# A change to a kernel

A Trainium2 kernel in raw Bass. Each change is traced through the code before it is run; then its result is given, and at the end why.

## The inputs

From the reference program:

~~~python
kernel_name = 'mk_early_fusion_embed_d1_tok_img256_r4_73974f'
~~~

The reference program's inputs, by name, type and shape:

~~~text
x: float32 [64, 64, 64, 3]
x_txt: int32 [64, 77]
L0_tok_fc0_w: float32 [3, 32]
L0_tok_fc0_b: float32 [32]
L0_tok_ln0_g: float32 [32]
L0_tok_ln0_b: float32 [32]
L0_tok_w1r: float32 [4, 32, 32, 12, 12]
L0_tok_w1i: float32 [4, 32, 32, 12, 12]
L0_tok_w2r: float32 [4, 32, 32, 12, 12]
L0_tok_w2i: float32 [4, 32, 32, 12, 12]
L0_tok_conv_w: float32 [4, 32, 32]
L0_tok_conv_b: float32 [4, 32]
L0_tok_ln_g: float32 [4, 32]
L0_tok_ln_b: float32 [4, 32]
L0_tok_fc1_w: float32 [32, 128]
L0_tok_fc1_b: float32 [128]
L0_tok_fc2_w: float32 [128, 64]
L0_tok_fc2_b: float32 [64]
L0_tok_fc3_w: float32 [64, 1]
L0_tok_fc3_b: float32 [1]
L0_txt_token_emb: float32 [8000, 64]
L0_txt_instr_emb: float32 [1024, 64]
L0_txt_arg_emb: float32 [1024, 64]
L0_txt_gamma: float32 [64]
L0_txt_beta: float32 [64]
L0_attn_W_qkv: float32 [192, 64]
L0_attn_W_proj: float32 [64, 64]
L0_attn_b_proj: float32 [64]
L0_attn_temperature: float32 [1]
L0_ffn_route_id: int32 [64]
L0_ffn_Wi: float32 [128, 64]
L0_ffn_bi: float32 [128]
L0_ffn_Wr: float32 [2, 16, 128, 128]
L0_ffn_br: float32 [2, 16, 128]
L0_ffn_Ws: float32 [2, 1, 128, 128]
L0_ffn_bs: float32 [2, 1, 128]
L0_ffn_Wo: float32 [64, 128]
L0_ffn_bo: float32 [64]
~~~

## The kernel

This version passes the check below. Parts that the changes do not touch are left out, as marked.

~~~python
import numpy as np
import concourse.bass as bass
from concourse import mybir
from contextlib import ExitStack, nullcontext
F32 = mybir.dt.float32
I32 = mybir.dt.int32
ALU = mybir.AluOpType
ACT = mybir.ActivationFunctionType
AX = mybir.AxisListType
IMGS, Y, X, C = 64, 64, 64, 32
PAIRS = IMGS // 2
KX, KYH = 12, 12
KY = 2 * KYH
MODES = KYH * KX
LAYERS = 4
CH = C // 2
STEM = 0
# ... lines 18 to 20 left out
TXT = 77
# ... lines 22 to 26 left out
def at_least(eng, sem, value):
    if isinstance(value, int) and value <= 0:
        return
    eng.wait_ge(sem, value)
def waits_apart(eng, passed):
    eng.sem_inc(passed, 1)
def couple(step, i, per, pairs=2):
# ... lines 34 to 36 left out
def each_step(eng, step, drain, per):
    couple(step, 0, per)
    couple(step, 1, per)
    with eng.Fori(2, COUPLES - 1) as i:
        couple(step, i, per)
    couple(step, COUPLES - 1, per)
    couple(step, COUPLES, per, drain)
def behind(i, p, j, lag, per):
    n, j = divmod(per * p + j - lag, per)
    i, p = i + n // 2, n % 2
    if isinstance(i, int) and not 0 <= i < COUPLES:
        return None
    return i, p, j
def token_network(nc, t, tokens):
    with ExitStack() as ctx:
        def sb(name, shape, dt=F32):
            return ctx.enter_context(nc.sbuf_tensor(name, shape, dt))
        def sem(name):
            return ctx.enter_context(nc.semaphore(name))
# ... lines 56 to 60 left out
        ho = [sb(f"ho{h}", [128, 8, 128]) for h in range(2)]
# ... lines 62 to 72 left out
        sums, root, inv, step = ([sb(f"{n}{h}", [128, 2, 16]) for h in range(2)] for n in ("sums", "root", "inv", "step"))
# ... lines 74 to 111 left out
        stem_gb = sb("stem_gb", [128, 4])
# ... lines 113 to 124 left out
        PAD = 64
        add = [a1[:, b, 0:PAD + TXT] for b in range(2)]
# ... lines 127 to 133 left out
        ps = ctx.enter_context(nc.psum_tensor("ps", [128, 8, 512], F32))
        def is_last(s):
            return isinstance(s, int) and s == LAYERS
        def main_ps(s, h, u):
            return ps[:, u if is_last(s) else 2 * h + u, :]
        def quad_ps(h):
            return ps[:, 0, 128 * h:128 * h + 128]
        def channel_ps(q):
            return ps[:, 1 + q, 0:256]
        t_mid, t_last = ps[:, 4, :], ps[:, 2, :]
        z_mid, z_last = [ps[:, 5 + c, :] for c in range(2)], [ps[:, 6 + c, 0:128] for c in range(2)]
        x_ps = ps[:, 6, 0:2 * MODES]
        a_ps = ps[:, 7, 0:8 * TRIG * 2]
        hx_ps = ps[:, 5, 0:256]
        xs_ps = ps[:, 6:8, 0:MODES]
        ax_ps, xk_ps = ps[:, 7, MODES:MODES + XCH * TRIG * 2], ps[:, 7, 512 - MODES:512]
        f1_ps, f2_ps, f3_ps = ps[:, 4:8, :], ps[:, 4:6, :], ps[:, 3, :]
# ... lines 151 to 175 left out
        t_ready = sem("t_ready")
        hc_ready = sem("hc_ready")
# ... lines 178 to 185 left out
        x_ready = sem("x_ready")
# ... lines 187 to 190 left out
        h_out = [sem(f"h_out{h}") for h in range(2)]
# ... lines 192 to 213 left out
        loads = [(wgram, t["fc0g"]), (pick, t["pick"]), (f0x, t["fc0x"]), (cb, t["conv_b"]), (cw, t["conv_w"]), (gbx, t["gbx"]), (lnp, t["lnp"]), (stem_gb, t["stem_gb"]),
# ... lines 215 to 223 left out
        def where(i, p, h, lag):
            c = behind(i, p, h, lag, 2)
            return c and (2 * c[0] + c[1], c[2])
# ... lines 227 to 254 left out
        def _(sp):
# ... lines 256 to 282 left out
            def store_h(s, g, h):
                sp.wait_ge(hc_ready, 4 * rank(s, g) + 2 * h + 2)
                waits_apart(sp, passed)
                sp.dma_start(h_half(g, h), ho[h][:].rearrange("p a n -> p (a n)")).then_inc(h_out[h], 16)
# ... lines 287 to 289 left out
            def stem_step(i, p, h):
                g = 2 * i + p
                if behind(i, p, h, 0, 2):
                    if p == 0 and h == 0:
                        load_w(0, i)
                    if h == 1 and (nxt := behind(i, p, 0, -4, 2)):
# ... lines 296 to 298 left out
                if h == 0 and not (isinstance(i, int) and g == 0) and behind(i, p, h, 0, 2) and (nxt := behind(i, p, h, -2, 2)):
# ... lines 300 to 302 left out
                if c := where(i, p, h, 3):
                    store_h(0, *c)
            each_step(sp, stem_step, 2, 2)
# ... lines 306 to 308 left out
            def between(s, final):
                for h in range(2):
                    sp.wait_ge(h_out[h], 16 * PAIRS * s)
# ... lines 312 to 322 left out
            def layer_pass(s):
                between(s, False)
                def step(i, p, h):
                    g = 2 * i + p
                    if p == 0 and h == 0 and behind(i, p, h, 0, 2):
                        load_w(s, i)
                    if nxt := where(i, p, h, -2):
# ... lines 330 to 332 left out
                    if h == 1 and behind(i, p, h, 0, 2) and (nxt := where(i, p, 0, -4)):
# ... lines 334 to 336 left out
                    if h == 0:
                        for lag in (3, 2):
                            if c := where(i, p, h, lag):
                                store_h(s, *c)
                each_step(sp, step, 2, 2)
            def last_pass(s):
                between(s, True)
                def step(i, p, h):
                    g = 2 * i + p
                    if behind(i, p, h, 0, 2) and (nxt := where(i, p, h, -4)):
# ... lines 347 to 353 left out
                    if h == 0 and (c := behind(i, p, 1, 4, 2)):
# ... lines 355 to 370 left out
                each_step(sp, step, 2, 2)
# ... lines 372 to 378 left out
        def _(pe):
            pe.wait_ge(const_in, NCONST)
            pe.wait_ge(consts_ready, CONSTS)
            def keep_awake(bank, columns, count):
                for _ in range(count):
                    if columns > 128:
                        moving = ident[:].unsqueeze(1).to_broadcast([128, columns // 128, 128])
                    else:
                        moving = ident[:, 0:columns]
                    nc.tensor.matmul(bank[:, 0:columns], ident[:], moving, start=True, stop=True)
# ... lines 389 to 434 left out
            def i1(s, g, first, end):
                if first == 0:
                    pe.wait_ge(gt_ready, rank(s, g) - PAIRS + 1)
                    pe.wait_ge(x_ready, PAIRS * s if isinstance(g, int) and g < 3 else rank(s, g) - 2)
# ... lines 439 to 452 left out
            def turn(s, b, g, h, k):
                n = 4 * rank(s, g) + 2 * h
                pe.wait_ge(hp_ready, n + 2)
                pe.wait_ge(hc_ready, n + k)
# ... lines 457 to 459 left out
                last.then_inc(t_ready, 1)
            def turn_last(g, h, k):
                n = 4 * rank(LAYERS, g) + 2 * h
                pe.wait_ge(norm_ready, n + 2)
                pe.wait_ge(hc_ready, n + k)
# ... lines 465 to 467 left out
                last.then_inc(t_ready, 1)
# ... lines 469 to 477 left out
                                                    hp[b][:, u, 8 * j + k].rearrange("p v r -> p (v r)"),
                                                    d1[:, a].rearrange("p x s -> p (x s)"),
                                                    start=True, stop=True, tile_position=(0, row))
                last.then_inc(a_psr, 1)
            def f2(s, b, g, m):
                if m == 0:
                    pe.wait_ge(a_ready, 4 * rank(s, g) + 4)
                    at_least(pe, x_ready, rank(s, g))
                for a in range(6):
                    for c in range(2):
                        o = KY * (6 * m + a)
                        last = nc.tensor.matmul(x_ps[64 * c:64 * c + 64, o:o + KY],
                                                asb[b][:, KX * m + 2 * a + c].rearrange("y c s -> y (c s)"),
                                                cy[:], start=True, stop=True, tile_position=(0, 64 * c))
                if m == 1:
                    last.then_inc(x_psr, 1)
            def turn_x(b, g, h):
                pe.wait_ge(norm_ready, 4 * g + 2 * h + 2)
                at_least(pe, hx_ready, 2 * g + h)
                for r in range(8):
                    q, a = divmod(r, 2)
                    last = nc.tensor.matmul(hx_ps[32 * q:32 * q + 16, 128 * a:128 * a + 128],
                                            hx[b].rearrange("p u k v r -> p (u k v) r")[:, :, 8 * h + r], ident[:],
                                            start=True, stop=True, tile_position=(0, 32 * q))
                last.then_inc(hx_psr, 1)
            def channels_out(g, h):
                pe.wait_ge(hx_ready, 2 * g + h + 1)
                at_least(pe, hc_ready, 4 * g + 2 * h)
                for q in range(4):
                    k = slice(32 * q, 32 * q + 32)
                    last = nc.tensor.matmul(channel_ps(q), f0x[k, 0, :], hxT[h][k], start=True, stop=True, tile_position=(32 * q, 0))
                    if q % 2:
                        last.then_inc(t_ready, 1)
            def f1_x(b, g):
                pe.wait_ge(norm_ready, 4 * g + 4)
                at_least(pe, xk_ready, g)
                for k in range(XCH):
                    for a in range(2):
                        for u in range(2):
                            row = 64 * a + 32 * u
                            last = nc.tensor.matmul(ax_ps[row:row + 32, 2 * TRIG * k:2 * TRIG * k + 2 * TRIG],
                                                    hx[b][:, u, k].rearrange("p v r -> p (v r)"),
                                                    d1[:, a].rearrange("p x s -> p (x s)"),
                                                    start=True, stop=True, tile_position=(0, row))
                last.then_inc(a_psr, 1)
            def f2_x(g):
                pe.wait_ge(a_ready, g + 1)
                at_least(pe, x_ready, g)
                for a in range(6):
                    for m in range(2):
                        for c in range(2):
                            row = 64 * m + 32 * c
                            last = nc.tensor.matmul(xk_ps[row:row + 2 * XCH, KY * a:KY * a + KY],
                                                    asx[:, KX * m + 2 * a + c].rearrange("y k s -> y (k s)"),
                                                    cy[:], start=True, stop=True, tile_position=(0, row))
                last.then_inc(xk_psr, 1)
            def modes_out(g):
                pe.wait_ge(xk_ready, g + 1)
                at_least(pe, x_ready, g)
                pe.wait_ge(a_ready, min(g + 2, PAIRS) if isinstance(g, int) else g + 2)
                for m in range(2):
                    k = slice(64 * m, 64 * m + 32 + 2 * XCH)
                    last = nc.tensor.matmul(xs_ps[:, m, :], f0x[k, 1, :], xk[k], start=True, stop=True, tile_position=(64 * m, 0))
                last.then_inc(x_psr, 1)
            def stem():
# ... lines 543 to 552 stand in the diff
                        f1_x(c[1], 2 * c[0] + c[1])
                    if c := behind(i, p, h, 2, 2):
# ... lines 555 to 563 stand in the diff
                    return nullcontext() if isinstance(g, int) else pe.If(g >= 2)
                def where_next(g):
                    return nullcontext() if isinstance(g, int) else pe.If(g < PAIRS - 1)
                def step(g):
                    edge = isinstance(g, int)
                    here = not edge or g < PAIRS
                    old, older = not edge or 1 <= g <= PAIRS, not edge or g >= 2
                    if here:
                        conv(s, 0, g, 0)
                    drain = edge and g == PAIRS
                    if older:
                        with where_older(g):
                            turn(s, 0, g - 2, 1, 1)
                            f2(s, 0, g - 2, 0)
                    if drain:
                        keep_awake(z_mid[0], 256, 1)
                    if old:
                        turn(s, 0, g - 1, 0, 0)
                    if older:
                        with where_older(g):
                            f2(s, 0, g - 2, 1)
                    if drain:
                        keep_awake(z_mid[0], 256, 1)
                    if old:
                        turn(s, 0, g - 1, 0, 1)
                    if drain:
                        keep_awake(z_mid[0], 512, 1)
                    if here:
                        widen(s, 0, g, 1)
                    if old:
                        f1(s, 0, g - 1, 0)
                    if here:
                        conv(s, 0, g, 1)
                    for j, piece in enumerate(((0, 6), (6, 11), (11, 16))):
                        if here:
                            with where_next(g):
                                i1(s, g + 1, *piece)
                        if drain:
                            keep_awake(z_mid[0], 128, 2)
                        if old and j == 2:
                            turn(s, 0, g - 1, 1, 0)
                        if old:
                            f1(s, 0, g - 1, j + 1)
                    if edge and g == 0:
                        keep_awake(ps[:, 7, :], 512, 3)
                    if edge and g == PAIRS + 1:
                        keep_awake(z_mid[0], 256, 1)
                    if not edge or g < PAIRS - 1:
                        with where_next(g):
                            widen(s, 0, g + 1, 0)
                widen(s, 0, 0, 0)
                step(0)
                with pe.Fori(1, PAIRS) as g:
                    step(g)
                step(PAIRS)
                step(PAIRS + 1)
            def mix(s):
                before = KY // 2 * (s - 1)
                pe.wait_ge(x_ready, PAIRS * s)
                pe.wait_ge(w_cent, COUPLES * s)
                pe.wait_ge(hc_ready, 4 * PAIRS * s)
                waits_apart(pe, passed)
                for e in range(KY // 2):
                    if e >= 4:
# ... lines 628 to 630 left out
                    for a in range(6):
                        for j in range(2):
                            for b in range(2):
                                k, mode = slice(64 * b, 64 * b + 64), KY * a + 2 * e + j
                                last = nc.tensor.matmul(
                                    ps[64 * j:64 * j + 64, 2 * (e % 4) + b, 64 * a:64 * a + 64],
# ... lines 637 to 641 left out
                keep_awake(ps[:, 0, :], 512, 6)
# ... lines 643 to 645 left out
            def fc1_rows(g, h, k):
                n = 4 * g + 2 * h + k
                pe.wait_ge(hc_ready, 4 * PAIRS * LAYERS + n + 1)
                at_least(pe, a2_ready, n)
                pe.wait_ge(zl_ready, batches_before(g, h, k))
                for y in range(4):
                    rows = slice(32 * y, 32 * y + 32)
                    last = nc.tensor.matmul(f1_ps[:, y, :], fc1[rows],
                                            ho[h][rows, 4 * k:4 * k + 4, :].rearrange("c a n -> c (a n)"),
# ... lines 655 to 678 left out
            def last_pass(s):
                def step(i, p, h):
                    g = 2 * i + p
                    heads, c, nxt = where(i, p, h, 2), where(i, p, h, 1), where(i, p, h, -2)
                    for k in range(2):
                        if heads:
                            fc1_rows(*heads, k)
                        if k == 0 and behind(i, p, h, 0, 2):
                            widen(s, p, g, h)
                            conv(s, p, g, h)
                        if k == 1 and (d := where(i, p, h, 3)):
# ... lines 690 to 696 left out
                each_step(pe, step, 2, 2)
# ... lines 698 to 711 left out
        def _(act):
# ... lines 713 to 721 left out
                    dst = sq[u][:, 0:C, :].rearrange("p (v c) n -> p v (c n)", v=2)
                nc.scalar.activation(dst, main_ps(s, h, u).rearrange("p (v n) -> p v n", v=2), ACT.Square
                                     ).then_inc(sq_ready, 1)
            def gelu(s, g, h, u):
                if u == 0 and h == 0:
                    act.wait_ge(a_psr, 4 * rank(s, g))
                if u == 0 and h == 1:
                    act.wait_ge(t_ready, 4 * rank(s, g))
                act.wait_ge(zt_ready, 4 * (rank(s, g) - PAIRS) + 2 * h + u + 1)
                nc.scalar.activation(hp_unit(0, h, u), zt[h][:, u].rearrange("p (n r) -> p n r", r=8), ACT.Gelu
                                     ).then_inc(hp_ready, 1)
            def hc_copy(s, g, h, k):
                if k == 0:
                    at_least(act, h_out[h], 16 * rank(s, g))
                act.wait_ge(t_ready, 4 * rank(s, g) + 2 * h + k + 1)
                dst = ho[h][:, 4 * k:4 * k + 4].rearrange("p a n -> p (a n)")
                if s is STEM:
                    src = ps[:, 1 + 2 * k:3 + 2 * k, 0:256]
                    nc.scalar.activation(dst.rearrange("p (q n) -> p q n", q=2), src, ACT.Identity, bias=stem_gb[:, 1:2], scale=stem_gb[:, 0:1]
                                         ).then_inc(hc_ready, 1)
                else:
                    nc.scalar.copy(dst, t_mid).then_inc(hc_ready, 1)
            def stem_root(g, h):
                act.wait_ge(var_ready, 4 * g + 2 * h + 2)
                nc.scalar.activation(root[h][:], sums[h][:], ACT.Sqrt).then_inc(root_ready, 1)
            def affine(g, h, k):
                act.wait_ge(t_ready, 4 * rank(LAYERS, g) + 2 * h + k + 1)
                nc.scalar.activation(ho[h][:, 4 * k:4 * k + 4].rearrange("p a n -> p (a n)"), t_last, ACT.Identity,
                                     bias=lnp[:, 1:2], scale=lnp[:, 0:1]).then_inc(hc_ready, 1)
            def a_copy(s, b, g, j):
                act.wait_ge(a_psr, 4 * rank(s, g) + j + 1)
                nc.scalar.copy(asb[b][:, :, 8 * j:8 * j + 8, :].rearrange("p x g s -> p g x s"),
                               a_ps.rearrange("p (g x s) -> p g x s", g=8, s=2)).then_inc(a_ready, 1)
            def z_copy(s, g):
                act.wait_ge(z_psr, rank(s, g) - PAIRS + 1)
                nc.scalar.copy(z_part(zb[0], CH, CH), z_mid[1][0:64 + 2 * TRIG].rearrange("k (c e n) -> k c e n", c=CH, e=2)
                               ).then_inc(zb_ready[1], 1)
            def x_copy(s, g):
                act.wait_ge(x_psr, rank(s, g) + 1)
                dst = xsb[:, :, bass.ds(2 * g, 2)]
                if s is STEM:
                    nc.scalar.activation(dst, xs_ps.rearrange("p m k -> p k m"), ACT.Copy, scale=stem_gb[:, 2:3]).then_inc(x_ready, 1)
                else:
                    nc.scalar.copy(dst, x_ps.rearrange("p (m k) -> p k m", m=2)).then_inc(x_ready, 1)
            def coefficients(s, g, n):
                if n == 0:
                    act.wait_ge(gt_in[0], 96 * (rank(s, g) - PAIRS + 1))
                dst, src = gt[0][:, :, :, n, :], gin[:, :, n].rearrange("k m a c -> k c m a")
                if n == 0:
                    nc.scalar.copy(dst, src)
                else:
                    nc.scalar.activation(dst, src, ACT.Copy, scale=side[:]).then_inc(gt_ready, 1)
            def hx_copy(g, h):
                act.wait_ge(hx_psr, 2 * g + h + 1)
                at_least(act, t_ready, 4 * g + 2 * h - 2)
                nc.scalar.copy(hxT[h], hx_ps).then_inc(hx_ready, 1)
            def ax_copy(g):
                act.wait_ge(a_psr, g + 1)
                at_least(act, xk_psr, g)
                nc.scalar.copy(asx.rearrange("p x k s -> p k x s"), ax_ps.rearrange("p (k x s) -> p k x s", k=XCH, s=2)
                               ).then_inc(a_ready, 1)
            def xk_copy(g):
                act.wait_ge(xk_psr, g + 1)
                at_least(act, x_psr, g)
                nc.scalar.copy(xk, xk_ps).then_inc(xk_ready, 1)
# ... lines 787 to 797 stand in the diff
                    if c := where(i, p, h, 2):
# ... lines 799 to 807 stand in the diff
                def even(i, p):
                    here, old, older, nxt = (where(i, p, 0, lag) for lag in (0, 2, 4, -2))
                    if here:
                        square(s, here[0], 0, 0)
                    if older:
                        hc_copy(s, older[0], 1, 1)
                    if here:
                        square(s, here[0], 0, 1)
                    if old:
                        gelu(s, old[0], 1, 0)
                        hc_copy(s, old[0], 0, 0)
                    if here and nxt:
                        coefficients(s, nxt[0], 0)
                    if old:
                        gelu(s, old[0], 1, 1)
                        hc_copy(s, old[0], 0, 1)
                    if older:
                        x_copy(s, older[0])
                    if here and nxt:
                        coefficients(s, nxt[0], 1)
                def odd(i, p):
                    here, old, nxt = (where(i, p, 0, lag) for lag in (0, 2, -2))
                    if old:
                        a_copy(s, 0, old[0], 0)
                    if here:
                        square(s, here[0], 1, 0)
                        square(s, here[0], 1, 1)
                    if old:
                        a_copy(s, 0, old[0], 1)
                        a_copy(s, 0, old[0], 2)
                    if nxt:
                        z_copy(s, nxt[0])
                    if old:
                        hc_copy(s, old[0], 1, 0)
                        a_copy(s, 0, old[0], 3)
                    if here:
                        gelu(s, here[0], 0, 0)
                        gelu(s, here[0], 0, 1)
                each_step(act, lambda i, p, h: odd(i, p) if h else even(i, p), 2, 2)
            def mix(s):
                for e in range(KY // 2):
                    stored(act, s, e)
                    act.wait_ge(mix_ready, KY // 2 * (s - 1) + e + 1)
                    nc.scalar.copy(gs[e % ROWBUFS][:, :, 1], by_group(ps[:, 2 * (e % 4) + 1, 0:KX * C])).then_inc(gs_ready[1], 1)
                    if e > 0:
                        store_rows(act, s, e - 1, 1)
                store_rows(act, s, KY // 2 - 1, 1)
                all_stored(act, s)
                load_rows(act, 0, 0, 1)
            def conv_weights(s):
                act.wait_ge(main_ready, 2 * PAIRS * s)
                nc.scalar.copy(cwl[:], cw[:, bass.ds(s - 1, 1)].rearrange("p a n -> p (a n)")).then_inc(cw_ready, 1)
            def gelu1(g, h, k):
                act.wait_ge(f1_psr, 4 * g + 2 * h + k + 1)
                for u in range(2):
                    nc.scalar.activation(a1[:, 2 * u:2 * u + 2, :], f1_ps[:, 2 * u:2 * u + 2, :], ACT.Gelu, bias=fc1b[:]
                                         ).then_inc(a1_ready, 1)
            def gelu2(g, h, k):
                act.wait_ge(f2_psr, 4 * g + 2 * h + k + 1)
                at_least(act, f3_psr, 2 * g + h - 1)
                nc.scalar.activation(a2h[h][k][:], f2_ps, ACT.Gelu, bias=fc2b[:]).then_inc(a2_ready, 1)
            def last_pass(s):
                def step(i, p, h):
                    heads, c = where(i, p, h, 2), where(i, p, h, 1)
                    for k in range(2):
                        if heads:
                            gelu1(*heads, k)
                        if k == 0 and behind(i, p, h, 0, 2):
# ... lines 876 to 881 left out
                each_step(act, step, 2, 2)
# ... lines 883 to 894 left out
            for h in range(2):
                act.wait_ge(h_out[h], 16 * PAIRS * LAYERS)
            last_pass(LAYERS)
        @block.vector
        def _(dve):
            def text_rows():
# ... lines 901 to 908 left out
                link(*[v.memset(tile, 0.0) for tile in (*add, *top)], v.memset(idx[:], 0), v.memset(tmhalf[:], -0.5))
                dve.wait_ge(txt_in, 48)
                link(v.tensor_scalar(add[0][:, PAD + 1:], state[:, 0:TXT - 1], 5.0, None, ALU.is_equal))
                link(v.tensor_tensor(top[0][:, PAD:], add[0][:, PAD:], pos, ALU.mult))
                b = 0
                for d in (1, 2, 4, 8, 16, 32, 64):
                    link(v.tensor_tensor(add[1 - b][:, PAD:], add[b][:, PAD:], add[b][:, PAD - d:PAD - d + TXT], ALU.add),
# ... lines 916 to 918 left out
                for half in range(2):
                    k, r, w = TH * half, slice(64 * half, 64 * half + 64), TH if half == 0 else TXT - TH
                    for m, src in enumerate((state[r, k:k + w], add[b][r, PAD + k:PAD + k + w], args[r, k:k + w])):
# ... lines 922 to 930 left out
            def text_sum():
                v, wide, link = nc.vector, [128, TH, 64], chained(0)
                dve.wait_ge(gathered, 16 * 3 * TH)
                for rows in (rows1, rows2):
                    link(*[v.tensor_tensor(emb[:, piece], emb[:, piece], tile, ALU.add) for piece, tile in rows])
                link(v.tensor_reduce(tstat[:], emb[:], axis=AX.X, op=ALU.add))
                link(v.tensor_scalar(tstat[:], tstat[:], 1.0 / 64, None, ALU.mult))
                link(v.tensor_tensor(emb[:], emb[:], tstat[:].unsqueeze(2).to_broadcast(wide), ALU.subtract))
            def text_squares():
                v, link = nc.vector, chained(TNORM - 8)
                link(*[v.tensor_tensor(tile, emb[:, piece], emb[:, piece], ALU.mult) for piece, tile in rows1])
                link(*[v.tensor_reduce(tstat[:, piece], tile, axis=AX.X, op=ALU.add) for piece, tile in rows1])
                link(v.tensor_scalar(tstat[:], tstat[:], 1.0 / 64, EPS, ALU.mult, ALU.add))
            def text_end(n):
                v, wide = nc.vector, [128, TH, 64]
                if n == 0:
                    dve.wait_ge(trstd_ready, 1)
                    v.tensor_tensor(emb[:], emb[:], tstat[:].unsqueeze(2).to_broadcast(wide), ALU.mult).then_inc(tnorm, 1)
                if n == 1:
                    dve.wait_ge(tnorm, TNORM - 2)
                    v.tensor_tensor(emb[:], emb[:], txt_gb[:, 0:1, :].to_broadcast(wide), ALU.mult).then_inc(tnorm, 1)
                if n == 2:
                    dve.wait_ge(tnorm, TNORM - 1)
                    v.tensor_tensor(emb[:], emb[:], txt_gb[:, 1:2, :].to_broadcast(wide), ALU.add).then_inc(tnorm, 1)
# ... lines 955 to 962 left out
            for n, (tile, mean, shape) in enumerate(small):
                nc.vector.tensor_reduce(mean, tile, axis=AX.X, op=ALU.add).then_inc(small_step, 1)
                dve.wait_ge(small_step, 2 * n + 1)
                nc.vector.tensor_scalar(mean, mean, 1.0 / C, None, ALU.mult).then_inc(small_step, 1)
# ... lines 967 to 971 left out
            nc.vector.tensor_tensor(gprod[:], wgram[:, 1:1 + XCH], wgram[:, 0:1].to_broadcast([128, XCH, C]), ALU.mult
                                    ).then_inc(small_step, 1)
            dve.wait_ge(small_step, steps + 1)
            nc.vector.tensor_reduce(gram[:], gprod[:], axis=AX.X, op=ALU.add).then_inc(small_step, 1)
            dve.wait_ge(small_step, steps + 2)
            nc.vector.tensor_tensor(gram[:], gram[:], pick[:, 32:32 + XCH], ALU.add).then_inc(small_step, 1)
            dve.wait_ge(small_step, steps + 3)
            wide = [128, 2, XCH, 16]
            nc.vector.tensor_tensor(quad[:], gram[:].unsqueeze(1).unsqueeze(3).to_broadcast(wide),
                                    pick[:, 0:32].rearrange("p (u n) -> p u n", u=2).unsqueeze(2).to_broadcast(wide), ALU.mult
# ... lines 982 to 988 left out
            nc.vector.tensor_scalar(stem_gb[:, 3:4], stem_gb[:, 3:4], float(Y * X), None, ALU.mult).then_inc(consts_ready, 1)
            for gain in (gbx[:, :, 0, :], lnp[:, 0:1], stem_gb[:, 0:1], stem_gb[:, 2:3]):
                nc.vector.tensor_scalar(gain, gain, float(np.sqrt(C)), None, ALU.mult).then_inc(consts_ready, 1)
            nc.vector.memset(ps[:, 4:8, :], 0.0).then_inc(consts_ready, 1)
            dve.wait_ge(consts_ready, CONSTS - 1)
            nc.vector.tensor_scalar(cb[:], cb[:], float(Y * X), None, ALU.mult).then_inc(consts_ready, 1)
            dve.wait_ge(consts_ready, CONSTS)
            def reduce(s, g, h, u):
# ... lines 997 to 1003 left out
                nc.vector.tensor_reduce(dst, src, axis=AX.X, op=ALU.add).then_inc(var_ready, 1)
            def normalise(s, g, h, u):
                n = 4 * rank(s, g) + 2 * h + u
                dve.wait_ge(rstd_ready, n + 1)
                if is_last(s):
                    dve.wait_ge(t_ready, 2 * (2 * rank(s, g) + h) - 2)
# ... lines 1010 to 1015 left out
                nc.vector.tensor_tensor(by_px(zt[h][:, u]), by_px(main_ps(s, h, u)), scale, ALU.mult).then_inc(norm_ready, 1)
            def by_input(tile, h):
                return tile.rearrange("p u k v r -> p u (k v) r")[:, :, :, 8 * h:8 * h + 8]
            def quad_form(i, p, h):
# ... lines 1020 to 1024 left out
                nc.vector.tensor_tensor(prod[h][:].rearrange("p u k (v r) -> p u (k v) r", v=2),
                                        quad_ps(h).rearrange("p (u k r) -> p u k r", u=2, r=8), by_input(xp[p], h), ALU.mult
                                        ).then_inc(prod_ready, 1)
                dve.wait_ge(prod_ready, q + 1)
                at_least(dve, root_ready, q - 1)
                nc.vector.tensor_reduce(sums[h][:], prod[h][:].rearrange("p u k n -> p u n k"), axis=AX.X, op=ALU.add
                                        ).then_inc(var_ready, 1)
                dve.wait_ge(var_ready, 2 * q + 1)
                nc.vector.tensor_scalar(sums[h][:], sums[h][:], C * EPS, None, ALU.max).then_inc(var_ready, 1)
            def stem_scale(g, h):
                q = 2 * g + h
                v = nc.vector
                dve.wait_ge(root_ready, q + 1)
                v.reciprocal(inv[h][:], root[h][:]).then_inc(newton, 1)
                dve.wait_ge(newton, 4 * q + 1)
                v.tensor_tensor(step[h][:], inv[h][:], inv[h][:], ALU.mult).then_inc(newton, 1)
                dve.wait_ge(newton, 4 * q + 2)
                v.scalar_tensor_tensor(step[h][:], step[h][:], -0.5, sums[h][:], ALU.mult, ALU.mult).then_inc(newton, 1)
                dve.wait_ge(newton, 4 * q + 3)
                v.scalar_tensor_tensor(inv[h][:], step[h][:], 1.5, inv[h][:], ALU.add, ALU.mult).then_inc(newton, 1)
            def stem_normalise(i, p, h):
                g = 2 * i + p
                dve.wait_ge(newton, 4 * (2 * g + h) + 4)
                if h == 0:
                    at_least(dve, a_psr, g - 1)
                    at_least(dve, hx_psr, 2 * (g - 1))
                for u in range(2):
                    part = (slice(None), u, slice(None), slice(None), slice(8 * h, 8 * h + 8))
                    nc.vector.tensor_tensor(hx[p][part], xp[p][part],
                                            inv[h][:, u].rearrange("p (v r) -> p v r", v=2).unsqueeze(1)
                                            .to_broadcast([128, XCH, 2, 8]), ALU.mult).then_inc(norm_ready, 1)
            def channels(s, which):
                return gbx[:, bass.ds(s, 1), which, :].rearrange("p a c -> p (a c)")
            def gain(s, g, h, u):
                z = zt[h][:, u].rearrange("p (c n) -> p c n", c=C)
                dve.wait_ge(norm_ready, 4 * rank(s, g) + 2 * h + u + 1)
                nc.vector.tensor_tensor(z, z, channels(s, 0).unsqueeze(2).to_broadcast([128, C, 16]), ALU.mult
                                        ).then_inc(gain_ready, 1)
            def bias(s, g, h, u):
                z = zt[h][:, u].rearrange("p (c n) -> p c n", c=C)
                dve.wait_ge(gain_ready, 4 * rank(s, g) + 2 * h + u + 1)
                nc.vector.tensor_tensor(z, z, channels(s, 1).unsqueeze(2).to_broadcast([128, C, 16]), ALU.add
                                        ).then_inc(zt_ready, 1)
            def z_copy(s, g):
                dve.wait_ge(z_psr, rank(s, g) - PAIRS + 1)
                nc.vector.tensor_copy(z_part(zb[0], 0, CH), z_mid[0][0:64 + 2 * TRIG].rearrange("k (c e n) -> k c e n", c=CH, e=2)
                                      ).then_inc(zb_ready[0], 1)
            def z_copy_last(b, g, h, e):
                dve.wait_ge(zl_psr, 4 * g + 2 * h + e + 1)
                for c in range(2):
                    nc.vector.tensor_copy(z_part_last(zb[b], CH * c + 8 * h + 4 * e, 4),
                                          z_last[c][0:64 + 2 * TRIG].rearrange("k (c n r) -> k c n r", c=4, r=8)
                                          ).then_inc(zl_ready, 1)
            def coefficients(b, g):
                dve.wait_ge(gt_in[b], 48 * (g - b) + 96 + 96 * (LAYERS - 1) * PAIRS * (1 - b))
                for n in range(2):
                    dst, src = gt[b][:, :, :, n, :], gin[:, :, n].rearrange("k m a c -> k c m a")
                    if n == 0:
                        nc.vector.tensor_copy(dst, src)
                    else:
                        nc.vector.tensor_scalar(dst, src, side[:], None, ALU.mult).then_inc(gt_ready, 1)
            def w_sum(s, i):
                dve.wait_ge(w_in, 16 * (COUPLES * s + i + 1))
                if not (isinstance(i, int) and i == 0 and s is STEM):
# ... lines 1089 to 1100 stand in the diff
                        stem_normalise(*old)
                    if p == 0 and h == 1 and here:
                        w_sum(STEM, i)
                for i in range(2):
                    couple(step, i, 2)
                text_rows()
                with dve.Fori(2, COUPLES) as i:
                    couple(step, i, 2)
                couple(step, COUPLES, 2, 3)
            def layer(s):
                def even(i, p):
                    here, old = where(i, p, 0, 0), where(i, p, 0, 1)
                    if old:
                        normalise(s, *old, 0)
                        gain(s, *old, 0)
                        bias(s, *old, 0)
                    if here:
                        reduce(s, *here, 0)
                    if old:
                        normalise(s, *old, 1)
                        gain(s, *old, 1)
                        bias(s, *old, 1)
                    if here:
                        reduce(s, *here, 1)
                def odd(i, p):
                    here, old = where(i, p, 1, 0), where(i, p, 1, 1)
                    if old:
                        normalise(s, *old, 0)
                        gain(s, *old, 0)
                        bias(s, *old, 0)
                    if here:
                        reduce(s, *here, 0)
                    if old:
                        normalise(s, *old, 1)
                    if here:
                        reduce(s, *here, 1)
                    if old:
                        gain(s, *old, 1)
                    if nxt := where(i, p, 0, -2):
                        z_copy(s, nxt[0])
                    if old:
                        bias(s, *old, 1)
                    if here and p == 0:
                        w_sum(s, i)
                each_step(dve, lambda i, p, h: odd(i, p) if h else even(i, p), 2, 2)
            def last_pass(s):
                def step(i, p, h):
                    c, nxt = where(i, p, h, 1), where(i, p, h, -2)
                    if c:
                        normalise(s, *c, 0)
                        normalise(s, *c, 1)
                    if behind(i, p, h, 0, 2):
                        reduce(s, 2 * i + p, h, 0)
                    if nxt:
                        z_copy_last(1 - p, *nxt, 0)
                    if behind(i, p, h, 0, 2):
                        reduce(s, 2 * i + p, h, 1)
                    if h == 1 and (soon := where(i, p, 0, -4)):
                        coefficients(p, soon[0])
                    if d := where(i, p, h, 3):
                        out_copy(*d, 1 - p if h else p)
                    if nxt:
                        z_copy_last(1 - p, *nxt, 1)
                    if isinstance(i, int) and i == 1 and p == 0:
# ... lines 1165 to 1167 left out
                each_step(dve, step, 2, 2)
            def out_copy(g, h, b):
# ... lines 1170 to 1172 left out
                nc.vector.tensor_scalar(hst[b][:, 512 * h:512 * h + 512], f3_ps, fc3b[:], None, ALU.add).then_inc(hst_ready, 1)
            def mix(s):
                for e in range(KY // 2):
                    stored(dve, s, e)
                    dve.wait_ge(mix_ready, KY // 2 * (s - 1) + e + 1)
                    copy = nc.vector.tensor_copy(gs[e % ROWBUFS][:, :, 0], by_group(ps[:, 2 * (e % 4), 0:KX * C]))
                    if e == 0:
# ... lines 1180 to 1182 left out
                        copy = nc.vector.tensor_tensor(dc, dc, cb[:, bass.ds(s - 1, 1), :]
                                                       .rearrange("p a (g c) -> p (a g) c", g=2), ALU.add)
                    copy.then_inc(gs_ready[0], 1)
            stem()
            dve.wait_ge(x_ready, PAIRS)
            nc.vector.tensor_scalar(xsb[:, 0, :], xsb[:, 0, :], stem_gb[:, 3:4], None, ALU.add).then_inc(dc_ready, 1)
# ... lines 1189 to 1204 left out
        def _(pool):
# ... lines 1206 to 1211 left out
            def w_centre(s, i):
                k = COUPLES * s + i
                chunk = wsb[:, bass.ds(i * WCH, WCH)]
                if s is STEM and isinstance(i, int) and i == 0:
# ... lines 1216 to 1218 left out
                nc.gpsimd.tensor_scalar(wmean[:], wmean[:], 1.0 / C, None, ALU.mult).then_inc(w_sub, 1)
# ... lines 1220 to 1224 left out
                nc.gpsimd.tensor_tensor(chunk[:, :, 0, :], chunk[:, :, 0, :], sgn[:].unsqueeze(2).to_broadcast([128, WCH, C]),
                                        ALU.mult).then_inc(w_cent, 1)
            def run_pass(s, final=False):
                def step(i, p, h):
                    if behind(i, p, h, 0, 2):
# ... lines 1230 to 1233 left out
                each_step(pool, step, 0, 2)
            def stem():
                paced = 4 * (COUPLES - 2)
                for i in range(COUPLES):
                    for j in range(4):
                        if j == 1:
                            w_centre(STEM, i)
# ... lines 1241 to 1270 left out
def attention_and_experts(nc, t, tokens, out):
    with ExitStack() as ctx:
        def sb(name, shape, dt=F32):
            return ctx.enter_context(nc.sbuf_tensor(name, shape, dt))
        def sem(name):
            return ctx.enter_context(nc.semaphore(name))
# ... lines 1277 to 1323 left out
        ps = ctx.enter_context(nc.psum_tensor("pst", [128, 8, 512], F32))
        s_ps = ps[:, 0:2, 0:4 * KEYS]
        p_ps = ps[0:KEYS, 2:4, :]
        o_ps = ps[:, 4, 0:3 * HEADS * (HD + 1)]
        fr_ps = [ps[:, 5, :], ps[:, 6, :]]
        ff_ps = ps[:, 7, :]
# ... lines 1330 to 1381 left out
        def at(i, p, b, lag):
            return behind(i, p, b, lag, 3)
# ... lines 1384 to 1386 left out
        def _(sp):
# ... lines 1388 to 1415 left out
            each_step(sp, step, 3, 3)
# ... lines 1417 to 1419 left out
        def _(pe):
# ... lines 1421 to 1554 left out
            each_step(pe, step, 2, 3)
        @block.scalar
        def _(act):
# ... lines 1558 to 1630 left out
            each_step(act, step, 2, 3)
        @block.vector
        def _(dve):
# ... lines 1634 to 1645 left out
            nc.vector.tensor_scalar(hmask[:], hmask[:], temp[:], None, ALU.mult).then_inc(t_setup, 1)
            def norm(x, n, sq, st, mu, va, chain, base, va_ready, g, free):
                wide = [128, 3, 64]
                nc.vector.tensor_reduce(st[:], x[:], axis=AX.X, op=ALU.add).then_inc(chain, 1)
                dve.wait_ge(chain, base + 4 * g + 1)
                nc.vector.tensor_scalar(mu[:], st[:], 1.0 / 64, None, ALU.mult).then_inc(chain, 1)
# ... lines 1652 to 1655 left out
                nc.vector.tensor_tensor(sq[:], n[:], n[:], ALU.mult).then_inc(chain, 1)
                dve.wait_ge(chain, base + 4 * g + 4)
                nc.vector.tensor_reduce(va[:], sq[:], axis=AX.X, op=ALU.add).then_inc(va_ready, 1)
            def norm_end(n, rs, rs_ready, n_ready, g):
                dve.wait_ge(rs_ready, 2 * g + 2)
                nc.vector.tensor_tensor(n[:], n[:], rs[:].unsqueeze(2).to_broadcast([128, 3, 64]), ALU.mult).then_inc(n_ready, 1)
# ... lines 1662 to 1668 left out
            def with_mask(i, p, b):
# ... lines 1670 to 1673 left out
                nc.vector.tensor_tensor(tile[:].rearrange("p (a h) k -> p a h k", a=2),
                                        s_ps.rearrange("p a (h k) -> p a h k", h=4),
                                        mask[:, b, :].unsqueeze(1).unsqueeze(1).to_broadcast([128, 2, 4, KEYS]),
                                        ALU.add).then_inc(sm_ready, 1)
# ... lines 1678 to 1683 left out
            def o_norm(i, p):
# ... lines 1685 to 1690 left out
                nc.vector.tensor_tensor(osb[:].rearrange("p b (h d) -> p (b h) d", h=HEADS),
                                        sums[:, :, 0:HD], rden[:].unsqueeze(2).to_broadcast([128, 3 * HEADS, HD]),
                                        ALU.mult).then_inc(osb_ready, 1)
            def residual(i, p):
# ... lines 1695 to 1698 left out
                nc.vector.tensor_tensor(h1[p][:], fr_ps[0][:, 0:192].rearrange("p (b d) -> p b d", b=3), xr[p][:], ALU.add
# ... lines 1700 to 1703 left out
            def weights(i, p):
                g = num(i, p)
                at_least(dve, y_psr, g - 1)
                for m in range(2):
                    e = dve.value_load(route[0:1, bass.ds(4 * i + 2 * p + m, 1)], min_val=0, max_val=EXPERTS - 1)
                    last = nc.vector.tensor_tensor(wc[p][:, :, m, :], wr[:, :, bass.ds(e, 1), :].rearrange("p l a n -> p l (a n)"),
                                                   ws[:], ALU.add)
                last.then_inc(wc_ready, 1)
            def final(i, p):
# ... lines 1713 to 1716 left out
                nc.vector.tensor_tensor(fin[p][:], ff_ps[:, 0:192].rearrange("p (b d) -> p b d", b=3), h1b[p][:], ALU.add
# ... lines 1718 to 1722 left out
            nc.vector.tensor_tensor(ws[:, :, 0:HID], ws[:, :, 0:HID], ident[:].unsqueeze(1).to_broadcast([128, 2, HID]), ALU.add
# ... lines 1724 to 1746 left out
            each_step(dve, step, 3, 3)
        @block.gpsimd
        def _(pool):
            pool.wait_ge(t_setup, 6)
            def power(va, rs, va_ready, rs_ready, i, p):
# ... lines 1752 to 1754 left out
                nc.gpsimd.tensor_scalar(va[:], va[:], 1.0 / 64, EPS, ALU.mult, ALU.add).then_inc(rs_ready, 1)
                pool.wait_ge(rs_ready, 2 * g + 1)
                nc.gpsimd.tensor_tensor(rs[:], va[:], mh[:], ALU.pow).then_inc(rs_ready, 1)
            def keys(i, p, m):
# ... lines 1759 to 1763 left out
                nc.gpsimd.tensor_tensor(km[p][:, m], kT[:, m:m + 1, :].to_broadcast(wide), hmask[:].unsqueeze(2).to_broadcast(wide),
                                        ALU.mult).then_inc(km_ready, 1)
# ... lines 1766 to 1770 left out
            def with_bias(i, p):
# ... lines 1772 to 1774 left out
                nc.gpsimd.tensor_tensor(h1b[p][:], h1[p][:], bo[:].unsqueeze(1).to_broadcast([128, 3, 64]), ALU.add
# ... lines 1776 to 1794 left out
            each_step(pool, step, 2, 3)
def layouts(inp):
# ... lines 1797 to 1840 left out
    out["stem_gb"] = np.stack([np.tile(np.repeat(sg, 2), 2), np.tile(np.repeat(sb_, 2), 2), np.tile(np.repeat(sg, 2), 2),
# ... lines 1842 to 1860 left out
    for b_ in range(3):
# ... lines 1862 to 1864 left out
        for m in range(2):
            mask[64 * m:64 * m + BLK, b_] = np.where(far, -1e30, 0)
    out["mask"] = mask
    head = np.where(np.arange(64)[:, None] // HD == np.arange(HEADS), HD ** -0.5, 0)
# ... lines 1869 to 1886 left out
    weight = np.where(kx == 0, 1.0, 2.0)[:, None] / (64 * 64)
# ... lines 1888 to 1915 left out
~~~

## The check

Each version is built for the chip and then run in the instruction-level simulator with its race detector on. The run must end, and the outputs must be finite and agree with the reference within bounds. A version can fail by a data race, a semaphore race, a deadlock, NaN or inf, wrong values, a read of memory that it has not written, or a refusal by the build. The simulator fills memory that was never written with NaN and refuses most reads of bytes that still belong to an earlier tile.

## Change 1, to the kernel above

~~~diff
--- before.py
+++ after.py
@@ -543,10 +543,12 @@
                 def step(i, p, h):
                     if behind(i, p, h, 0, 2):
                         widen_stem(p, i, h)
-                    if p == 1 and h == 1 and behind(i, p, h, 0, 2):
-                        at_least(pe, x_ready, 2 * i - 1)
+                    if h == 0 and (c := where(i, p, h, 5)):
+                        modes_out(c[0])
+                    if h == 1 and (c := where(i, p, h, 3)):
+                        at_least(pe, x_ready, c[0] - 1)
                         waits_apart(pe, passed)
-                        keep_awake(xs_ps[:, 0, :], 112, 3)
+                        keep_awake(ps[:, 6, :], 256, 1)
                     if c := where(i, p, h, 3):
                         channels_out(*c)
                     if h == 1 and (c := behind(i, p, h, 2, 2)):
@@ -555,9 +557,7 @@
                         turn_x(c[1], 2 * c[0] + c[1], h)
                     if h == 0 and (c := where(i, p, h, 3)):
                         f2_x(c[0])
-                    if h == 1 and (c := where(i, p, h, 4)):
-                        modes_out(c[0])
-                each_step(pe, step, 2, 2)
+                each_step(pe, step, 3, 2)
                 pe.sem_inc(a_psr, 3 * PAIRS)
             def layer(s):
                 def where_older(g):
@@ -787,11 +787,13 @@
             def stem():
                 def step(i, p, h):
                     g, out = 2 * i + p, where(i, p, h, 3)
+                    if h == 0 and (c := where(i, p, h, 5)):
+                        x_copy(STEM, c[0])
                     if out:
                         hc_copy(STEM, *out, 0)
                     if behind(i, p, h, 0, 2):
                         stem_root(g, h)
-                    if out:
+                    if out and h == 0:
                         hc_copy(STEM, *out, 1)
                     if h == 1 and (c := where(i, p, h, 2)):
                         ax_copy(c[0])
@@ -799,9 +801,7 @@
                         hx_copy(*c)
                     if h == 0 and (c := where(i, p, h, 3)):
                         xk_copy(c[0])
-                    if h == 1 and (c := where(i, p, h, 4)):
-                        x_copy(STEM, c[0])
-                each_step(act, step, 2, 2)
+                each_step(act, step, 3, 2)
                 act.sem_inc(a_ready, 3 * PAIRS)
                 act.sem_inc(sq_ready, 4 * PAIRS)
             def layer(s):
@@ -1089,12 +1089,19 @@
                     dve.wait_ge(w_cent, COUPLES * s + i)
                 nc.vector.tensor_reduce(wmean[:], wsb[:, bass.ds(i * WCH, WCH)],
                                         axis=AX.X, op=ALU.add).then_inc(w_mean, 1)
+            def hc_half(g, h):
+                at_least(dve, h_out[h], 16 * g)
+                dve.wait_ge(t_ready, 4 * g + 2 * h + 2)
+                nc.vector.tensor_scalar(ho[h][:, 4:8, :].rearrange("p (q a) n -> p q (a n)", q=2), ps[:, 3:5, 0:256],
+                                        stem_gb[:, 0:1], stem_gb[:, 1:2], ALU.mult, ALU.add).then_inc(hc_ready, 1)
             def stem():
                 def step(i, p, h):
                     old = behind(i, p, h, 1, 2)
                     here = behind(i, p, h, 0, 2)
                     if here:
                         quad_form(i, p, h)
+                    if h == 1 and (c := where(i, p, h, 3)):
+                        hc_half(*c)
                     if old:
                         o = 2 * old[0] + old[1]
                         stem_scale(o, old[2])
~~~

### Trace

1. The diff, in order.
- PE stem: `modes_out` moves from `h == 1`, lag 4, at the end of the step, to `h == 0`, lag 5, near the top. It touches banks 6 and 7, `x_psr`, `xk_ready`, `x_ready`, `a_ready`.
- PE stem: `keep_awake` now runs for each pair at `h == 1`, on `ps[:, 6, :]`, 256 columns, once, behind `x_ready >= c[0] - 1`. The drain goes from 2 to 3.
- ACT stem: `x_copy(STEM, ...)` moves to the top at `h == 0`, lag 5. `hc_copy(..., 1)` runs only for `h == 0`. The drain becomes 3.
- DVE: new `hc_half` reads banks 3 and 4, writes `ho[h][:, 4:8]`, waits `h_out` and `t_ready`, and increments `hc_ready`. It is called at `h == 1`, lag 3.

2. Does every half still have exactly one writer? With n = 2g+h, `where(i, p, h, 3)` gives n-3. At ACT `h == 0` that is (g-2, 1), so ACT keeps k=1 for half 1. At DVE `h == 1` it is (g-1, 0): p=0 gives divmod(-2, 2) = (-1, 0), hence i-1, p=1, half 0. DVE therefore takes k=1 for half 0. The sets are complementary. The last, (31, 0), falls at n=65, inside DVE's `couple(step, COUPLES, 2, 3)`. The first, (0, 0), falls at n=3. In `Fori(2, COUPLES)` i-1 is never negative. The total stays 4 per pair, 128 in all, which is what `mix(1)` waits for with `4 * PAIRS * s`.

3. Two engines now increment `hc_ready`. Can a wait be met by the wrong increments? For (g, 0), base 4g, ACT k=0 waits `t_ready >= 4g+1` and DVE waits `4g+2`. They may finish in either order, passing through 4g+1. The printed stem waits are `4*g + 2*h` in `channels_out` and `4*rank + 2*h + 2` in `store_h`, all even. Reaching 4g+2 needs both, because the next increments, (g, 1), need `t_ready` above 4g+2. Only `channels_out(g, 1)` raises it, after `at_least(pe, hc_ready, 4 * g + 2 * h)`. Likewise `channels_out(g, 0)` needs 4g, so nothing for pair g increments early. Odd waits (`turn`, n+k) start at 129, after the stem. Closed.

4. Data of `hc_half`. `channel_ps(q)` is bank 1+q; `t_ready` rises after q=1 and q=3. PE matmuls complete in program order by the Trainium skill's TensorE page, so `t_ready >= 4g+2` covers banks 3 and 4. ACT at that time reads `ps[:, 1:3, 0:256]`, banks 1 and 2. The PSUM page makes any two engines in one bank and quadrant collide; these banks are disjoint. PE rewrites banks 3 and 4 only after `hc_ready >= 4g+2`. ACT's k=1 for half 1 comes after that too. Closed.

5. `ho[0][:, 4:8]` must be free. `at_least(dve, h_out[h], 16 * g)` waits for g full stores of that half, the last being (g-1, 0). The store of (g, 0) waits for 4g+2, both writers. Layer 1's ACT write waits `16 * rank`, covering all stem stores. Closed.

6. Legality: output [128, 4, 128] becomes [128, 2, 256]; input `ps[:, 3:5, 0:256]` is [128, 2, 256]. There is one PSUM tensor input, an fp32 SBUF output, and two fp32 [P, 1] scalars of the same tensor. ALU.mult then add with columns 0 and 1 equals ACT's scale and bias. DVE passed `consts_ready, CONSTS` before the stem, so the scaled `stem_gb` is ready. There is no second SBUF tensor input, so no quadrant hazard.

7. The moved `modes_out`. At n=2g, n-5 is (g-3, 1). First trip: g=3, pair 0. Middle: g=10, pair 7. Last: pair 31 at g=34. In the drain, i=16, p=2, divmod(-1, 2) = (-1, 1), giving i=15, p=1, pair 31. Drain 3 covers it on PE and ACT. At p=0 in the loop the lag gives i-2, and i starts at 2. All other calls at p=2 give i=16 or more, hence None.

8. Bank 7 collisions with `modes_out(g-3)`. It waits `a_ready >= g-1`, so `ax_copy(g-2)` is complete; `f1_x` has been issued only through g-2. `xk_ready >= g-2` closes `xk_copy(g-3)`, and `f2_x` has been issued only through g-3. `x_ready >= g-3` closes the earlier `x_copy`. After it, `f2_x(g-2)` waits `x_ready >= g-2`, so `x_copy(g-3)` has left bank 7. `f1_x(g-1)` at 2g+1 waits `xk_ready >= g-1`. Closed. For pair 31 the `min(g + 2, PAIRS)` gives 32, which is reachable.

9. Buffer `xk`: `xk_copy(g-2)` waits `x_psr >= g-2`, meaning `modes_out(g-3)` has read `xk`. PE issues that before `f2_x(g-2)`. Closed.

10. Does `keep_awake` on bank 6 destroy unread modes? At n=2g+1, c=(g-1, 0), so the wait is `x_ready >= g-2`. Copies 0 to g-3 are complete, and `modes_out` has been issued through g-3. Nothing unread is left. At g=1 and 2 the wait vanishes (-1, 0), and no `modes_out` exists before g=3. At g=3 it is 1; at g=32 it is 30, and copy 29 is the newest. `widen_stem` is left out, but `quad_ps` is bank 0. DVE in the stem reads banks 0, 3 and 4. 256 columns fit one bank, with `ident` broadcast to [128, 2, 128]. Closed.

11. Deadlock between the engines. ACT 2g opens on `x_psr >= g-2`, raised by PE 2g after `widen_stem`; that `modes_out` needs ACT through 2g-1. PE 2g+1 needs only the first operation of ACT 2g, then for `channels_out(g-1, 0)` it needs `hc_ready` 4(g-1), from ACT 2g, and `hx_ready` 2g-1, from the `hx_copy` of ACT 2g. ACT 2g needs DVE's `quad_form` of 2g and PE's `f2_x` and `turn_x` of 2g. DVE 2g+1 then waits on PE 2g+1, with its own `quad_form` already issued. PE 2g+2's half-1 channels need DVE 2g+1 only. Every edge goes to an earlier step or earlier in the same one.

12. Can DVE's `h_out` wait close a cycle through SP? DVE at 2g+1 needs store (g-2, 0), from SP step 2g-1. SP's load waits are partly left out; `stem_normalise` for n=2g-1 is done by DVE at 2g, before `hc_half`, so a buffer release of that step is available. `text_rows` sits between couples and waits `txt_in`, whose issuer is left out; the printed lines show no loop back.

13. Bulk increments. `pe.sem_inc(a_psr, 3 * PAIRS)` comes after `modes_out(31)`, which waited `a_ready >= 32`, so `ax_copy(31)` has finished. `act.sem_inc(a_ready, ...)` comes after `x_copy(31)`'s wait on `modes_out(31)`, past PE's last `a_ready` wait. No early wait is met. `passed` rises more often, and no printed line waits on it.

14. Forecast: no fault was found. The riskiest new access is DVE's read of banks 3 and 4 with its shared increment of `hc_ready`. It is closed by `at_least(pe, hc_ready, 4 * g + 2 * h)` in `channels_out`, which needs both engines' increments. What risk remains lies in the left-out SP and `widen_stem` waits. The version should pass.

Verdict before the run: it passes the check (chance of passing: 86 in 100).

### Result

The version passed the check. It also gave the right result on a Trainium2 chip.

## Why change 1 passed

A near version deadlocked:

~~~text
DeadlockException: Deadlock detected!
simulate(): machine quiescent with 12 timeline(s) still parked — deadlock:
  Core 0: ACT waits for PE, PE waits for ACT.
  The program has branches, so an instruction said to be still to come may never run.
  Core 0: ACT is stuck at I-5692 (Activation, kernel.py:740): t_ready (Sem126) is 4 and must be >= 5. PE I-1316 (Matmult, kernel.py:508) would add 1, but comes 4 instructions after I-1311, where PE is stuck; 68 more instructions would add to it.
[cut]
~~~

From that version to this one:

~~~diff
--- before.py
+++ after.py
@@ -547,5 +547,5 @@
                         modes_out(c[0])
                     if h == 1 and (c := where(i, p, h, 3)):
-                        at_least(pe, x_ready, c[0])
+                        at_least(pe, x_ready, c[0] - 1)
                         waits_apart(pe, passed)
                         keep_awake(ps[:, 6, :], 256, 1)
~~~

The place most easily broken is the PE wait before the filler matmul: `at_least(pe, x_ready, c[0] - 1)`. The change delays modes to lag 5. Number the steps n = 2g+h. At n = 2g+1 the wait has c[0] = g-1, so it asks for g-2. The newest `modes_out` already issued is g-3, and its `x_copy` makes `x_ready` exactly g-2. The filler overwrites bank 6, so this is also enough: every mode written so far has been copied.

The near version asked for g-1, the copy of modes that PE itself issues only at n = 2g+2. The first nonzero case is n = 5: it needs `x_ready >= 1`, while `modes_out(0)` stands at n = 6. PE therefore never reaches `channels_out(1, 0)`. ACT, at n = 5, is in `hc_copy` for pair 1, half 0, k = 0, which needs `t_ready` 4+0+0+1 = 5; two earlier calls gave 4. The message says the same: `t_ready` is 4, must be >= 5, and Matmult I-1316 would add 1 four instructions after I-1311, where PE is stuck. That I-1311 is this wait is likely; the printed part does not name its semaphore.

The rule comes from the code: an in-order queue cannot wait for work that depends on its own later instruction.

The trace in hindsight. The forecast was right. Steps 10 and 11 decided it: wait g-2 against newest copy g-3, and ACT's opening copy needing modes that PE issued earlier. Step 14 ranked DVE's bank read as riskiest, while the near version broke at the wait of step 10.

Step 11 is false in "PE 2g+2's half-1 channels need DVE 2g+1 only". `channels_out(g-1, 1)` needs `hc_ready` 4g-2, which includes ACT's k=0 copy at 2g+1, and `hx_ready` 2g, from ACT's `hx_copy` at 2g+1. Those are earlier steps, so no cycle follows.

Steps 11, 12 and 14 rested partly on left-out conditions and waits in PE and SP. The pass settles them for deadlock in the simulator; the chip run gave the right result.

To carry over. When producer and consumer are moved to a later pipeline step, recount every wait on their semaphore in the producer's own queue: at that step it may ask only for copies whose producer has already been issued there, and it must still cover all data about to be overwritten.
